# A change to a kernel

A Trainium2 kernel in raw Bass. Each change is traced through the code before it is run; then its result is given, and at the end why.

## The inputs

From the reference program:

~~~python
kernel_name = 'mk_adj_preln_d4_adj_r2_c4ac04'
~~~

The reference program's inputs, by name, type and shape:

~~~text
x: float32 [64, 128, 256]
adj: int32 [128, 128]
L0_gnn_Wq: float32 [256, 256]
L0_gnn_bq: float32 [256]
L0_gnn_Wk: float32 [256, 256]
L0_gnn_bk: float32 [256]
L0_gnn_Wv: float32 [256, 256]
L0_gnn_bv: float32 [256]
L0_gnn_Wo: float32 [256, 256]
L0_gnn_bo: float32 [256]
L1_gnn_W: float32 [256, 512]
L1_gnn_b: float32 [256]
L2_gnn_W_heads: float32 [4, 256, 256]
L2_gnn_a_heads: float32 [4, 512]
L2_gnn_W_out: float32 [1024, 256]
L2_gnn_a_out: float32 [512]
L2_gnn_w1: float32 [256, 256]
L2_gnn_b1: float32 [256]
L2_gnn_w2: float32 [256, 256]
L2_gnn_b2: float32 [256]
L2_gnn_ln_gamma: float32 [256]
L2_gnn_ln_beta: float32 [256]
L3_gnn_W: float32 [256, 128]
L3_gnn_a: float32 [2, 128, 1]
~~~

## The kernel

This version passes the check below. Parts that the changes do not touch are left out, as marked.

~~~python
import numpy as np
import concourse.bass as bass
from concourse import mybir
from contextlib import ExitStack
FP32 = mybir.dt.float32
BF16 = mybir.dt.bfloat16
F32R = mybir.dt.float32r
INT32 = mybir.dt.int32
ALU = mybir.AluOpType
ACT = mybir.ActivationFunctionType
AX = mybir.AxisListType
N = 128
D = 256
KC = D // N
G = 2
# ... lines 16 to 26 left out
    def group(self, lag):
        g = self.t - lag
        there = not isinstance(g, int) or 0 <= g < self.groups
        return there, g, (self.phase - lag) % 2
    def quarter(self, lag):
        return (self.phase - lag) % 4
def run_steps(eng, groups, step, turn=2, deepest=3, begun=-2):
    first = (max(deepest, begun - 1) + turn) // turn * turn
    for t in range(begun, first):
        step(Step(t, t % turn, groups))
    with eng.Fori(first // turn, (groups - 2) // turn) as i:
        for u in range(turn):
            step(Step(i * turn + u, u, groups))
    for t in range((groups - 2) // turn * turn, groups + deepest):
        step(Step(t, t % turn, groups))
# ... lines 42 to 49 left out
def positive(n):
    return not isinstance(n, int) or n > 0
def build_program(nc, x, adj, L0_gnn_Wq, L0_gnn_bq, L0_gnn_Wk, L0_gnn_bk, L0_gnn_Wv, L0_gnn_bv, L0_gnn_Wo,
# ... lines 53 to 55 left out
    B = x.shape[0]
    NG = B // G
# ... lines 58 to 61 left out
    with ctx:
        def sb(name, shape, dt=FP32):
            return ctx.enter_context(nc.sbuf_tensor(name, shape, dt))
        def sem(name):
            return ctx.enter_context(nc.semaphore(name))
        x_all = sb("x_all", [N, B, D])
# ... lines 68 to 78 left out
        low_rows = consts[:, N + 4:N + 5]
        head_rows = consts[:, N + 5:].rearrange("p (h n) -> p h n", h=H2)
        ident_bf = sb("ident_bf", [N, N], BF16)
# ... lines 82 to 88 stand in the diff
        edge = sb("edge", [N, N])
        deg = sb("deg", [N, 1])
        edges = sb("edges", [N, 1])
# ... lines 92 to 142 left out
        with ExitStack() as early:
# ... lines 144 to 147 left out
            wout = sb_early("wout", [N, H2 * KC, D + 2])
            prod = sb_early("prod", [N, H2 * D])
            with ExitStack() as layer0:
# ... lines 151 to 157 stand in the diff
                kT = sb_0("kT", [N, KC, G, N])
                v1 = sb_0("v1", [N, 2, G, H0, DH])
                rsumT = sb_0("rsumT", [N, KC, G, N])
# ... lines 161 to 172 stand in the diff
        wh_hi = sb("wh_hi", [N, KC, H2, D], F32R)
        wh_lo = sb("wh_lo", [N, KC, H2, D], F32R)
        wout_hi = sb("wout_hi", [N, H2 * KC, D + 2], F32R)
# ... lines 176 to 178 left out
        bank = [ctx.enter_context(nc.psum_tensor(f"bank{i}", [N, 512], FP32)) for i in range(8)]
# ... lines 180 to 199 left out
        weights_T = sem("weights_T")
        weights_dve = sem("weights_dve")
        weights_act = sem("weights_act")
        late_setup = sem("late_setup")
        out_stored = sem("out_stored")
        class Pre:
            def __init__(self, k):
# ... lines 207 to 209 left out
                self.bias = sem(f"bias{k}")
                self.x = sem(f"x_done{k}")
        pre = [Pre(k) for k in range(4)]
# ... lines 213 to 219 left out
        def pre_dve(dve, k, at):
# ... lines 221 to 226 left out
            if k == 3 or early(k, g):
                dve.wait_ge(pre[k - 1].x, g + 1)
# ... lines 229 to 231 left out
        def stats_written(dve, k, at):
            there, k, g, p = pre_group(k, at, -2)
            if there:
                dve.wait_ge(pre[k].stats, g * 2 + 1)
# ... lines 236 to 243 left out
        def pre_pool(pool, k, at):
# ... lines 245 to 249 left out
            if early(k, g):
                pool.wait_ge(pre[k - 1].h, NG + g - 1)
            elif positive(g - 1):
                pool.wait_ge(s.h, g - 1)
            nc.gpsimd.tensor_tensor(var_eps[:, p, :], mv[:, p, :, 1], eps_tile[:, :], ALU.add).then_inc(s.norm, 1)
# ... lines 255 to 257 left out
            nc.gpsimd.tensor_tensor(mean_rstd[:, p, :], mv[:, p, :, 0], rstd[:, p, :], ALU.mult).then_inc(s.norm, 1)
            pool.wait_ge(s.norm, g * 4 + 3)
            nc.gpsimd.tensor_tensor(shift[:, p, :], mean_rstd[:, p, :], minus_one[:, :], ALU.mult).then_inc(s.norm, 1)
        def pre_act(act, k, at, lag=-1):
            there, k, g, p = pre_group(k, at, lag)
            if not there:
                return
            s = pre[k]
            act.wait_ge(s.norm, g * 4 + 4)
            for c in range(G):
                last = nc.scalar.activation(h[:, p, c, :], x_all[:, bass.ds(g * G + c, 1), :].rearrange("p a d -> p (a d)"),
                                            ACT.Relu, bias=shift[:, p, c:c + 1], scale=rstd[:, p, c:c + 1])
            last.then_inc(s.h, 1)
        def x_group(g):
            return x_all[:, bass.ds(g * G, G), :]
        def bias_pool(pool, k, at, row):
# ... lines 274 to 276 left out
            pool.wait_ge(pre[k].h, g + 1)
            nc.gpsimd.tensor_tensor(x_group(g), x_group(g), row[:, :, :].broadcast_to([N, G, D]), ALU.add).then_inc(pre[k].bias, 1)
# ... lines 279 to 293 left out
        av_full = sem("av_full")
        rsum0_step = sem("rsum0_step")
        rT_full = sem("rT_full")
# ... lines 297 to 308 stand in the diff
        hT2 = sem("hT2")
        f_full = sem("f_full")
        lr_step = sem("lr_step")
# ... lines 312 to 369 left out
        for dst, src in ((degb_row, L1_gnn_b), (b2_row, L2_gnn_b2),
                         (gamma_row, L2_gnn_ln_gamma), (beta_row, L2_gnn_ln_beta)):
# ... lines 372 to 386 left out
        def _(sp):
            sp.dma_start(consts[:, 0:N + 5], shape_consts[:, 0:N + 5]).then_inc(ident_loaded, 16)
            sp.dma_start(x_group(0), x_d[:, 0:G, :]).then_inc(x_loaded[0], 16)
            for i, w in enumerate((L0_gnn_Wq, L0_gnn_Wk, L0_gnn_Wv, L0_gnn_Wo)):
                sp.dma_start(raw[:, i], w.rearrange("(c p) d -> p c d", p=N)).then_inc(w_loaded[i], 16)
            sp.dma_start(x_group(1), x_d[:, G:2 * G, :]).then_inc(x_loaded[1], 16)
            sp.dma_start(bo_row[:, 0, :], L0_gnn_bo.partition_broadcast(N)).then_inc(rows_loaded, 16)
            for p in range(2):
                sp.wait_ge(x_loaded[p], 16)
                sp.dma_start(x_group(2 + p), x_d[:, (2 + p) * G:(3 + p) * G, :]).then_inc(x_loaded[p], 16)
# ... lines 397 to 407 left out
        def _(pool):
# ... lines 409 to 422 left out
            if PHASES > 1:
                pool.wait_ge(late_setup, LATE_DONE)
                def step1(at):
# ... lines 426 to 428 left out
            if PHASES > 2:
                def step2(at):
# ... lines 431 to 433 left out
                    if there:
                        pool.wait_ge(y_step, g * 3 + 3)
                        nc.gpsimd.tensor_tensor(var_y[:, :], mv_y[:, :, 1], eps_tile[:, :], ALU.add).then_inc(y_norm, 1)
# ... lines 437 to 447 left out
        def _(dve):
# ... lines 449 to 454 left out
            def key_weights():
                dve.wait_ge(weights_T, 2)
                nc.vector.tensor_copy(wkT_hi[:, :, :], bank[5][:, :].rearrange("p (c o) -> p c o", c=2)).then_inc(weights_dve, 1)
                dve.wait_ge(weights_act, 1)
                low_weights(4, wqT_lo, wqT_hi)
            def low_weights(i, lo, hi):
                nc.vector.tensor_tensor(lo[:, :, :], bank[i][:, :].rearrange("p (c o) -> p c o", c=2), hi[:, :, :].bitcast(FP32),
                                        ALU.subtract).then_inc(weights_dve, 1)
            def other_weights():
                dve.wait_ge(weights_dve, 1)
                low_weights(5, wkT_lo, wkT_hi)
                dve.wait_ge(weights_act, 2)
# ... lines 467 to 475 left out
            def value_bias():
                dve.wait_ge(weights_T, 4)
                nc.vector.tensor_copy(woT[:, :, :], bank[7][:, :].rearrange("p (c o) -> p c o", c=2)).then_inc(weights_dve, 1)
# ... lines 479 to 485 left out
            def output_bias():
                dve.wait_ge(weights_T, 5)
# ... lines 488 to 505 left out
            def late_product(t):
# ... lines 507 to 509 left out
                if 2 * H2 <= j < 4 * H2:
                    k = slice(j % H2 * KC, (j % H2 + 1) * KC)
                    late(nc.vector.tensor_tensor(prod4, wout[:, k, 0:D], a_out_rows[:, j // H2 - 2:j // H2 - 1, :].broadcast_to([N, KC, D]), ALU.mult))
                if 4 * H2 <= j < 4 * H2 + 2:
                    s = j - 4 * H2
                    late(nc.vector.tensor_tensor(prod3, w3[:, :, 0:F3], a3_rows[:, s:s + 1, :].broadcast_to([N, KC, F3]), ALU.mult))
            def late_sum(t):
# ... lines 517 to 520 left out
                    late(nc.vector.reduce_sum(wout[:, j % H2 * KC:(j % H2 + 1) * KC, D + j // H2 - 2], prod4, AX.X))
                if 4 * H2 <= j < 4 * H2 + 2:
                    late(nc.vector.reduce_sum(w3[:, :, F3 + j - 4 * H2], prod3, AX.X))
# ... lines 524 to 535 stand in the diff
                def probs_T(r):
                    dve.wait_ge(pT0_full, gb * 4 + r + 1)
                    if positive(gb) and r == 1:
# ... lines 539 to 558 left out
                if b:
# ... lines 560 to 562 left out
                    nc.vector.reciprocal(rsum0[:, :, :], sum0[:, pb]).then_inc(rsum0_step, 1)
                moments_dve(0, at)
                if b:
                    dve.wait_ge(rsum0_step, gb * 2 + 1)
                    nc.vector.tensor_scalar(rwide0[:, :, :].rearrange("p i (r e) -> p (i r) e", e=DH),
                                            rsum0[:, :, :].rearrange("p i r -> p (i r)").unsqueeze(2).broadcast_to([N, 4 * 4, DH]),
                                            poison[:, :], None, ALU.add).then_inc(rsum0_step, 1)
                    probs_T(3)
                n, gn, _ = at.group(-1)
                if n:
                    dve.wait_ge(hT0_hi, gn + 1)
                    nc.vector.tensor_tensor(hT_lo[:, :, :, :], bank[0][:, :].rearrange("p (k c n) -> p k c n", k=KC, c=G),
                                            hT_hi[:, :, :, :].bitcast(FP32), ALU.subtract).then_inc(hT0_lo, 1)
# ... lines 576 to 584 left out
                if b:
# ... lines 586 to 589 left out
                    nc.vector.tensor_tensor(att0T[:, :, :, :], bank[2][:, :].rearrange("p (k c n) -> p k c n", k=KC, c=G),
                                            rsumT[:, :, :, :], ALU.mult).then_inc(aT_ready, 1)
                def top(r):
# ... lines 593 to 596 left out
                    nc.vector.tensor_scalar(negtop0[:, r, :], negtop0[:, r, :], float(DH) ** -0.5, None, ALU.mult).then_inc(top0_step, 1)
# ... lines 598 to 602 left out
                if b and isinstance(gb, int) and gb == NG - 1:
                    low_weights1()
                if b:
                    dve.wait_ge(o_full, gb + 1)
                    dve.wait_ge(pre[0].bias, gb + 1)
                    nc.vector.tensor_tensor(x_group(gb), bank[3][:, :].rearrange("p (c d) -> p c d", c=G), x_group(gb),
                                            ALU.add).then_inc(pre[0].x, 1)
# ... lines 610 to 643 stand in the diff
                o2, go, po = at.group(2)
                l, gl, pl = at.group(3)
                e, ge, pe_ = at.group(4)
                def elu_head(i):
                    dve.wait_ge(hd2_exp, gm * 4 + i + 1)
                    nc.vector.tensor_scalar(em[:, i % 2], em[:, i % 2], 1.0, -1.0, ALU.min, ALU.add).then_inc(hd2_elu, 1)
# ... lines 650 to 652 left out
                def low_head(i, gm):
                    dve.wait_ge(hd2_hi, gm * 4 + i + 1)
                    nc.vector.tensor_tensor(headsT_lo[:, i].rearrange("p k c n -> p k (c n)"), em[:, i % 2],
                                            headsT_hi[:, i].rearrange("p k c n -> p k (c n)").bitcast(FP32), ALU.subtract).then_inc(hd2_lo, 1)
                def soft(c):
                    dve.wait_ge(scores2, g * 2 + c + 1)
                    nc.vector.scalar_tensor_tensor(probs[:, c], probs[:, c], LEAK2, probs[:, c], ALU.mult, ALU.max).then_inc(soft2, 1)
                    dve.wait_ge(soft2, g * 4 + c * 2 + 1)
                    nc.vector.tensor_reduce(negtop2[:, c, :], probs[:, c], AX.X, ALU.max, negate=True).then_inc(soft2, 1)
                def normalise(c):
# ... lines 663 to 665 left out
                    nc.vector.tensor_tensor(probs[:, c], probs[:, c], rsum2[:, c, :].unsqueeze(2).broadcast_to([N, H2, N]),
                                            ALU.mult).then_inc(soft2n, 1)
# ... lines 668 to 672 left out
                if f:
                    dve.wait_ge(hT2_high, g + 1)
                    nc.vector.tensor_tensor(hT2_lo[:, :, :, :], bank[0][:, :].rearrange("p (k c n) -> p k c n", k=KC, c=G),
                                            hT2_hi[:, :, :, :].bitcast(FP32), ALU.subtract).then_inc(hT2, 1)
                if e:
                    dve.wait_ge(y_full, ge + 1)
                    if positive(ge):
                        dve.wait_ge(pre[2].x, ge)
                    nc.vector.tensor_tensor(y[:, :], bank[7][:, :].rearrange("p (c d) -> p c d", c=G),
                                            b2_row[:, :, :].broadcast_to([N, G, D]), ALU.add).then_inc(y_step, 1)
# ... lines 683 to 685 left out
                if f:
# ... lines 687 to 691 left out
                    nc.vector.scalar_tensor_tensor(f_part[:, :], f_high[:, :].bitcast(FP32), low_rows[0:64], bank[0][0:64, 0:N],
                                                   ALU.mult, ALU.add).then_inc(lr_step, 1)
                    dve.wait_ge(lr_step, g * 4 + 2)
                    nc.vector.tensor_scalar(left[:, :], f_part[:, :], left_mul[0:64], left_add[0:64], ALU.mult, ALU.add)
                    nc.vector.tensor_scalar(right_rows[:, :], f_part[:, :], right_mul[0:64], right_add[0:64],
                                            ALU.mult, ALU.add).then_inc(lr_step, 1)
                    dve.wait_ge(lr_step, g * 4 + 3)
                    nc.vector.tensor_tensor(right[:, :, :], right_rows[:, :].unsqueeze(1).broadcast_to([64, H2, N]),
                                            head_rows[0:64], ALU.mult).then_inc(lr_step, 1)
                    if not positive(g):
                        for half in range(2):
                            heads = slice(2 * half, 2 * half + 2)
                            dve.wait_ge(w_hi, 4 + half)
                            nc.vector.tensor_tensor(wh_lo[:, :, heads], wh[:, :, heads], wh_hi[:, :, heads].bitcast(FP32),
                                                    ALU.subtract).then_inc(w_lo, 1)
                if l:
                    dve.wait_ge(scores3, gl + 1)
                    nc.vector.scalar_tensor_tensor(t3[:, 0], t3[:, 0], LEAK2, t3[:, 0], ALU.mult, ALU.max).then_inc(top3, 1)
# ... lines 710 to 748 left out
                if l:
                    dve.wait_ge(at3_exp, gl + 1)
                    nc.vector.tensor_scalar(em3[:, :, :, :], em3[:, :, :, :], 1.0, -1.0, ALU.min, ALU.add).then_inc(at3_elu, 1)
# ... lines 752 to 759 left out
                    nc.vector.tensor_tensor(outT_lo[:, :, :, :], outT[:, :, :, :], outT_hi[:, :, :, :].bitcast(FP32),
                                            ALU.subtract).then_inc(outT_ready, 1)
# ... lines 762 to 771 left out
                if l:
# ... lines 773 to 775 left out
                    nc.vector.tensor_tensor(uT_lo[:, :, :, :], uT[:, :, :, :], uT_hi[:, :, :, :].bitcast(FP32),
                                            ALU.subtract).then_inc(u_ready, 1)
                if e:
# ... lines 779 to 785 left out
                    dve.wait_ge(pre[2].bias, ge + 1)
                    for c in range(G):
                        xs = x_all[:, bass.ds(ge * G + c, 1), :].rearrange("p a d -> p (a d)")
                        last = nc.vector.scalar_tensor_tensor(xs, y[:, c, :], rstd_y[:, c:c + 1], xs, ALU.mult, ALU.add)
                    last.then_inc(pre[2].x, 1)
# ... lines 791 to 793 left out
                if isinstance(at.t, int) and at.t == 0:
                    dve.wait_ge(w_hi, 6)
                    nc.vector.tensor_tensor(flat(wout_lo), flat(wout), flat(wout_hi).bitcast(FP32), ALU.subtract).then_inc(w_lo, 1)
            def step3(at):
                n, gn, _ = at.group(-1)
# ... lines 799 to 802 left out
                if e:
                    dve.wait_ge(at4_full, ge + 1)
                    if positive(ge):
                        dve.wait_ge(pre[3].x, ge)
                    nc.vector.reciprocal(rsum4_c[:, :], sum4[:, pe_, :]).then_inc(rsum4, 1)
                if m:
                    dve.wait_ge(h3_ready, gm + 1)
                    xs = x_all[:, bass.ds(gm * G, G), F3:D]
                    nc.vector.tensor_tensor(xs, xs, h3[:, at.quarter(1), :, 0:F3], ALU.add)
                stats_written(dve, 3, at)
                if e:
                    dve.wait_ge(rsum4, ge + 1)
                    for c in range(G):
                        xs = x_all[:, bass.ds(ge * G + c, 1), 0:F3].rearrange("p a d -> p (a d)")
                        last = nc.vector.scalar_tensor_tensor(xs, bank[4][:, c * F3:(c + 1) * F3], rsum4_c[:, c:c + 1], xs, ALU.mult, ALU.add)
                    last.then_inc(pre[3].x, 1)
                moments_dve(3, at)
                if m:
                    dve.wait_ge(scores4, gm + 1)
                    nc.vector.scalar_tensor_tensor(t4[:, pm], t4[:, pm], LEAK3, t4[:, pm], ALU.mult, ALU.max).then_inc(soft4, 1)
                    dve.wait_ge(soft4, gm * 3 + 1)
                    nc.vector.tensor_tensor(t4[:, pm], t4[:, pm], neg3[:, :].unsqueeze(1).broadcast_to([N, G, N]), ALU.add).then_inc(soft4, 1)
# ... lines 825 to 827 left out
                if n:
                    dve.wait_ge(hT3_full, gn + 1)
                    if positive(gn):
                        dve.wait_ge(w3_full, gn)
                    nc.vector.tensor_copy(hT[:, :, :, :], bank[0][:, :].rearrange("p (k c n) -> p k c n", k=KC, c=G)).then_inc(hT3, 1)
            run_steps(dve, NG, step2, deepest=4, begun=0)
            run_steps(dve, NG, step3, 4, begun=LAST_BEGUN)
        @block.scalar
# ... lines 836 to 845 stand in the diff
                def probs_T(r):
                    act.wait_ge(pT0_full, gb * 4 + r + 1)
                    if positive(gb) and r == 0:
                        act.wait_ge(av_full, gb)
                    nc.scalar.copy(probsT[:, r], bank[2][:, :].rearrange("p (k n) -> p k n", k=4)).then_inc(pT0_act, 1)
                def exp(r, g, p):
# ... lines 852 to 854 left out
                    for i in range(4):
                        last = nc.scalar.activation(probs[:, r, i, :], bank[4 + r][:, i * N:(i + 1) * N], ACT.Exp,
                                                    bias=negtop0[:, r, i:i + 1], scale=float(DH) ** -0.5,
# ... lines 858 to 873 left out
                n, gn, _ = at.group(-1)
                if f:
# ... lines 876 to 878 left out
                    nc.scalar.copy(v1[:, p, :, :, :].rearrange("p c h e -> p (c h e)"), bank[1][:, :]).then_inc(v_ready, 1)
                if b:
                    probs_T(2)
                if n:
                    if not positive(gn):
                        high_weights(2, wvT_hi)
                    act.wait_ge(hT0_full, gn + 1)
                    if positive(gn):
                        act.wait_ge(v_full, gn)
                    nc.scalar.copy(hT_hi[:, :, :, :], bank[0][:, :].rearrange("p (k c n) -> p k c n", k=KC, c=G)).then_inc(hT0_hi, 1)
                if b:
# ... lines 890 to 892 left out
                    nc.scalar.copy(rsumT[:, :, :, :], bank[3][:, :].rearrange("p (k c n) -> p k c n", k=KC, c=G)).then_inc(rT_ready, 1)
                if isinstance(at.t, int) and at.t == NG:
                    high_weights1()
                ahead, ga, _ = at.group(-2)
                if ahead and positive(ga - 1) or isinstance(ga, int) and NG <= ga < NG + 2:
                    act.wait_ge(hT0_full, ga - 1)
                pre_act(act, 0, at, -2)
# ... lines 900 to 902 left out
            def high_weights(i, dst):
                act.wait_ge(weights_T, i + 1)
                nc.scalar.copy(dst[:, :, :], bank[4 + i][:, :].rearrange("p (c o) -> p c o", c=2)).then_inc(weights_act, 1)
            act.dma_start(adj_i[:, :], adj).then_inc(adj_loaded, 16)
            for dst, src in ((bq_c, L0_gnn_bq), (bk_c, L0_gnn_bk), (bv_c, L0_gnn_bv), (b1_c, L2_gnn_b1)):
                act.dma_start(dst[:, :], src).then_inc(rows_loaded, 16)
            act.wait_ge(pool_setup, 1)
            nc.scalar.copy(warm[:, :], pow_half[:, :])
# ... lines 911 to 935 stand in the diff
                o2, go, po = at.group(2)
                l, gl, pl = at.group(3)
                def project_out(j):
                    act.wait_ge(whs_full, g * 4 + j + 1)
                    nc.scalar.copy(whs[:, p, j // 2, j % 2 * 2 * D:(j % 2 + 1) * 2 * D], bank[1 + j % 2][:, :]).then_inc(whs_ready, 1)
# ... lines 941 to 946 left out
                def high_head(i, gm):
# ... lines 948 to 950 left out
                    nc.scalar.copy(headsT_hi[:, i].rearrange("p k c n -> p k (c n)"), em[:, i % 2]).then_inc(hd2_hi, 1)
# ... lines 952 to 963 left out
                def probs_T(c):
# ... lines 965 to 967 left out
                    nc.scalar.copy(probsT[:, c], bank[3 + c][:, :].rearrange("p (h n) -> p h n", h=H2)).then_inc(pT2_ready, 1)
                if f:
                    act.wait_ge(hT2_full, g + 1)
                    nc.scalar.copy(hT2_hi[:, :, :, :], bank[0][:, :].rearrange("p (k c n) -> p k c n", k=KC, c=G)).then_inc(hT2_high, 1)
                    if not positive(g):
                        act.wait_ge(o1_full, NG)
                        for half in range(2):
                            heads = slice(2 * half, 2 * half + 2)
                            nc.scalar.copy(wh_hi[:, :, heads], wh[:, :, heads]).then_inc(w_hi, 1)
# ... lines 977 to 983 left out
                if l:
# ... lines 985 to 989 left out
                    for c in range(G):
                        last = nc.scalar.activation(t3[:, 0, c, :], bank[7][:, c * N:(c + 1) * N], ACT.Identity,
                                                    bias=wh2[:, pl, c, D:D + 1])
# ... lines 993 to 1012 left out
                if l:
# ... lines 1014 to 1016 left out
                    nc.scalar.copy(p3T[:, :, :], bank[7][:, 0:G * N].rearrange("p (c n) -> p c n", c=G)).then_inc(pT3_ready, 1)
# ... lines 1018 to 1035 left out
                n, gn, _ = at.group(-1)
                if n and positive(gn - 1):
                    act.wait_ge(hT2_full, gn - 1)
# ... lines 1039 to 1054 left out
                if isinstance(at.t, int) and at.t == 0:
                    nc.scalar.copy(flat(wout_hi), flat(wout)).then_inc(w_hi, 1)
                if o2:
# ... lines 1058 to 1060 left out
                    nc.scalar.copy(wh2[:, po, 0, :], bank[5][:, 0:D + 2]).then_inc(wh2_act, 1)
                last_stage_step(at, 6, step3)
            def step3(at):
# ... lines 1064 to 1066 left out
                if m:
# ... lines 1068 to 1070 left out
                    for c in range(G):
                        last = nc.scalar.activation(t4[:, pm, c, :], bank[2][:, c * N:(c + 1) * N], ACT.Identity,
                                                    bias=h3[:, at.quarter(1), c, F3:F3 + 1])
                    last.then_inc(scores4, 1)
                if l:
# ... lines 1076 to 1078 left out
                    nc.scalar.copy(p4T[:, :, :], bank[3][:, 0:G * N].rearrange("p (c n) -> p c n", c=G)).then_inc(pT4_ready, 1)
                if f:
# ... lines 1081 to 1083 left out
                    nc.scalar.copy(h3[:, at.quarter(0)], bank[1][:, 0:G * (F3 + 2)].rearrange("p (c d) -> p c d", c=G)).then_inc(h3_ready, 1)
                n, gn, _ = at.group(-1)
                if n and positive(gn - 1):
                    act.wait_ge(hT3_full, gn - 1)
# ... lines 1088 to 1099 left out
        def _(pe):
            pe.wait_ge(ident_loaded, 16)
            for i in range(4):
# ... lines 1103 to 1106 left out
                last.then_inc(weights_T, 1)
            def value_bias():
                pe.wait_ge(dve_setup, BV_DONE)
                pe.wait_ge(weights_dve, 5)
                for k in range(KC):
                    last = nc.tensor.matmul(bank[2][:, 0:D], bv_wide[:, k, :], woT[:, k, :], start=(k == 0), stop=(k == KC - 1))
                last.then_inc(weights_T, 1)
            def transpose_group(dst, src):
                for k in range(KC):
                    for c in range(G):
                        last = nc.tensor.transpose(dst[:, (k * G + c) * N:(k * G + c + 1) * N], src[:, c, k * N:(k + 1) * N], ident)
                return last
            def neighbours(dst, column, stop):
                for c in range(G):
                    last = nc.tensor.matmul(dst[:, c * N:(c + 1) * N], column[:, c, :].broadcast_to([N, N]), ident, is_transpose=True,
                                            start=c == 0 or stop, stop=stop)
                return last
# ... lines 1124 to 1133 stand in the diff
                f, g, p = at.group(0)
                b, gb, pb = at.group(1)
                def project_T(dst, w_hi, w_lo):
                    for o in range(KC):
                        for k in range(KC):
                            for w, src in ((w_hi, hT_hi), (w_lo, hT_hi), (w_hi, hT_lo)):
                                last = nc.tensor.matmul(dst[:, o * G * N:(o + 1) * G * N], w[:, k, o * N:(o + 1) * N],
                                                        src[:, k].rearrange("p c n -> p (c n)"),
                                                        start=(k == 0 and w is w_hi and src is hT_hi), stop=(k == KC - 1 and src is hT_lo))
# ... lines 1143 to 1149 left out
                def probs_T(r):
# ... lines 1151 to 1153 left out
                    if positive(gb) and r == 1:
                        pe.wait_ge(pre[0].x, gb)
# ... lines 1156 to 1162 left out
                if f:
# ... lines 1164 to 1166 left out
                    if not positive(g):
                        pe.wait_ge(weights_act, 1)
# ... lines 1169 to 1176 left out
                if f:
                    pe.wait_ge(q_ready, g + 1)
                    if not positive(g):
                        pe.wait_ge(weights_act, 2)
# ... lines 1181 to 1186 left out
                n, gn, pn = at.group(-1)
                if n:
                    pe.wait_ge(pre[0].h, gn + 1)
                    if positive(gn):
                        pe.wait_ge(k_ready, gn)
                    transpose_group(bank[0], h[:, pn]).then_inc(hT0_full, 1)
# ... lines 1193 to 1230 left out
                if b:
                    pe.wait_ge(aT_ready, gb + 1)
                    for c in range(G):
                        for k in range(KC):
                            last = nc.tensor.matmul(bank[3][:, c * D:(c + 1) * D], att0T[:, k, c, :], woT[:, k, :],
                                                    start=(k == 0), stop=(k == KC - 1))
# ... lines 1237 to 1275 stand in the diff
                o2, go, po = at.group(2)
                l, gl, pl = at.group(3)
                e, ge, pe_ = at.group(4)
                def features():
                    first = True
                    for c in range(G):
                        cols = slice((1 - c) * DH, (3 - c) * DH)
                        for k in range(KC):
                            for w, src in ((wf_hi, hT2_hi), (wf_lo, hT2_hi), (wf_hi, hT2_lo)):
                                last = nc.tensor.matmul(bank[0][0:2 * DH, 0:N], w[:, k, cols], src[:, k, c, :], start=first,
                                                        stop=(c == G - 1 and k == KC - 1 and src is hT2_lo))
# ... lines 1287 to 1332 left out
                def second_ffn():
                    pe.wait_ge(u_ready, ge * 2 + 2)
                    for c in range(G):
                        for k in range(KC):
                            for src, w in ((uT_hi, ffn2_hi), (uT_hi, ffn2_lo), (uT_lo, ffn2_hi)):
                                last = nc.tensor.matmul(bank[7][:, c * D:(c + 1) * D], src[:, k, c, :], w[:, k, :], start=False,
                                                        stop=(c == G - 1 and k == KC - 1 and src is uT_lo))
                    last.then_inc(y_full, 1)
                def scores():
# ... lines 1342 to 1347 stand in the diff
                        rows = slice(c * 32, (c + 1) * 32)
                        nc.tensor.matmul(bank[1 + c][:, :], left[rows, :], right[rows].rearrange("p h n -> p (h n)"),
                                         start=False, stop=True).then_inc(s2_full, 1)
# ... lines 1351 to 1369 left out
                def first_ffn():
                    pe.wait_ge(outT_ready, gl * 2 + 2)
                    for o in range(KC):
                        for k in range(KC):
                            for w, src in ((ffn1_hi, outT_hi), (ffn1_lo, outT_hi), (ffn1_hi, outT_lo)):
                                last = nc.tensor.matmul(bank[7][:, o * G * N:(o + 1) * G * N], w[:, k, o * N:(o + 1) * N],
                                                        src[:, k].rearrange("p c n -> p (c n)"),
                                                        start=(k == 0 and w is ffn1_hi and src is outT_hi), stop=(k == KC - 1 and src is outT_lo))
                    last.then_inc(u_full, 1)
                if f:
                    pe.wait_ge(pre[2].h, g + 1)
# ... lines 1381 to 1388 stand in the diff
                        if positive(gm):
                            pe.wait_ge(hd2_elu, gm * 8 - 2 + 2 * c)
# ... lines 1391 to 1438 left out
            def step3(at):
                n, gn, pn = at.group(-1)
# ... lines 1441 to 1464 left out
                if l:
                    pe.wait_ge(pT4_ready, gl + 1)
                    if positive(gl):
                        pe.wait_ge(pre[3].x, gl)
# ... lines 1469 to 1471 left out
                if n:
                    pe.wait_ge(pre[3].h, gn + 1)
                    if positive(gn):
                        pe.wait_ge(hT3, gn)
# ... lines 1476 to 1506 left out
~~~

## The check

Each version is built for the chip and then run in the instruction-level simulator with its race detector on. The run must end, and the outputs must be finite and agree with the reference within bounds. A version can fail by a data race, a semaphore race, a deadlock, NaN or inf, wrong values, a read of memory that it has not written, or a refusal by the build. The simulator fills memory that was never written with NaN and refuses most reads of bytes that still belong to an earlier tile.

## Change 1, to the kernel above

~~~diff
--- before.py
+++ after.py
@@ -82,7 +82,7 @@
         ones = sb("ones", [N, N])
         adj_i = sb("adj_i", [N, N], INT32)
         adj_f = sb("adj_f", [N, N])
-        adjT = sb("adjT", [N, N])
+        adjT_hi, adjT_lo = [sb(name, [N, N], F32R) for name in ("adjT_hi", "adjT_lo")]
         hide0 = sb("hide0", [N, 4, N], BF16)
         hide2 = sb("hide2", [N, 4, N], BF16)
         neg3 = sb("neg3", [N, N])
@@ -151,7 +151,6 @@
                 sb_0 = taker(layer0)
                 wqT_hi, wqT_lo, wkT_hi, wkT_lo, wvT_hi, wvT_lo = [
                     sb_0(f"w{w}T_{part}", [N, KC, D], F32R) for w in "qkv" for part in ("hi", "lo")]
-                woT = sb_0("woT", [N, KC, D])
                 hT_hi = sb_0("hT_hi", [N, KC, G, N], F32R)
                 hT_lo = sb_0("hT_lo", [N, KC, G, N], F32R)
                 qT = sb_0("qT", [N, KC, G, N])
@@ -161,12 +160,13 @@
                 att0T = sb_0("att0T", [N, KC, G, N])
                 rwide0 = sb_0("rwide0", [N, 4, 4 * DH])
                 bv_wide = sb_0("bv_wide", [N, KC, N])
+                woT = sb_0("woT", [N, KC, D])
             with ExitStack() as layer1:
                 sb_1 = taker(layer1)
-                w1T_hi = sb_1("w1T_hi", [N, 2 * KC, D], F32R)
-                w1T_lo = sb_1("w1T_lo", [N, 2 * KC, D], F32R)
-                hd = sb_1("hd", [N, 2, G, D])
-                hdT_hi, hdT_lo, ahT_hi, ahT_lo = [sb_1(name, [N, 2, KC, G, N], F32R) for name in ("hdT_hi", "hdT_lo", "ahT_hi", "ahT_lo")]
+                w1T_hi = sb_1("w1T_hi", [N, KC, 2 * D], F32R)
+                w1T_lo = sb_1("w1T_lo", [N, KC, 2 * D], F32R)
+                hT1_hi, hT1_lo = [sb_1(name, [N, 2, KC, G, N], F32R) for name in ("hT1_hi", "hT1_lo")]
+                mj_hi, mj_lo = [sb_1(name, [N, 2, G, D], F32R) for name in ("mj_hi", "mj_lo")]
         whs = sb("whs", [N, 2, G, H2 * D])
         headsT_hi = sb("headsT_hi", [N, H2, KC, G, N], F32R)
         headsT_lo = sb("headsT_lo", [N, H2, KC, G, N], F32R)
@@ -297,12 +297,14 @@
         rT_ready = sem("rT_ready")
         aT_ready = sem("aT_ready")
         o_full = sem("o_full")
-        hd_ready = sem("hd_ready")
-        hdT_full = sem("hdT_full")
+        hT1_full = sem("hT1_full")
+        hT1_high = sem("hT1_high")
+        hT1_low = sem("hT1_low")
         w1_lo = sem("w1_lo")
-        hdT_ready = [sem("hdT_hi_ready"), sem("hdT_lo_ready")]
-        ahT_full = sem("ahT_full")
-        ahT_ready = [sem("ahT_hi_ready"), sem("ahT_lo_ready")]
+        m1_full = sem("m1_full")
+        mj_high = sem("mj_high")
+        mj_low = sem("mj_low")
+        mi_added = sem("mi_added")
         o1_full = sem("o1_full")
         hT2_full = sem("hT2_full")
         hT2_high = sem("hT2_high")
@@ -524,12 +526,11 @@
                 if j == 4 * H2 + 2:
                     late(nc.vector.tensor_copy(wh_f[:, :, 2 * H2:4 * H2], wh_f[:, :, 0:2 * H2]))
             def low_weights1():
-                for i in range(2):
-                    dve.wait_ge(weights_act, 4 + i)
-                    nc.vector.tensor_tensor(w1T_lo[:, i * 2:i * 2 + 2, :], bank[4 + i][:, :].rearrange("p (c o) -> p c o", c=2),
-                                            w1T_hi[:, i * 2:i * 2 + 2, :].bitcast(FP32), ALU.subtract).then_inc(w1_lo, 1)
-                dve.wait_ge(pre[1].h, 1)
-                nc.vector.tensor_scalar(hd[:, 0], h[:, 0], deg[:, :], None, ALU.mult).then_inc(hd_ready, 1)
+                dve.wait_ge(weights_act, 3)
+                nc.vector.tensor_tensor(adjT_lo[:, :], bank[6][:, 0:N], adjT_hi[:, :].bitcast(FP32), ALU.subtract).then_inc(w1_lo, 1)
+                for k in range(KC):
+                    dve.wait_ge(weights_act, 4 + k)
+                    nc.vector.tensor_tensor(w1T_lo[:, k, :], bank[4 + k][:, :], w1T_hi[:, k, :].bitcast(FP32), ALU.subtract).then_inc(w1_lo, 1)
             def step0(at):
                 f, g, p = at.group(0)
                 b, gb, pb = at.group(1)
@@ -610,34 +611,45 @@
             run_steps(dve, NG, step0, deepest=LATE_FIRST + 4 * H2 + 3)
             assert late_count[0] == LATE_DONE
             def step1(at):
+                n, gn, pn = at.group(-1)
+                b, gb, pb = at.group(1)
+                z, gz, pz = at.group(2)
                 pre_dve(dve, 1, at)
-                f, g, p = at.group(0)
-                b, gb, pb = at.group(1)
                 stats_written(dve, 1, at)
-                if f:
-                    for ready, hi, lo, b0 in ((hdT_ready, hdT_hi, hdT_lo, 0), (ahT_ready, ahT_hi, ahT_lo, 2)):
-                        dve.wait_ge(ready[0], g + 1)
-                        nc.vector.tensor_tensor(lo[:, p], bank[b0 + p][:, :].rearrange("p (k c n) -> p k c n", k=KC, c=G),
-                                                hi[:, p].bitcast(FP32), ALU.subtract).then_inc(ready[1], 1)
+                if b:
+                    dve.wait_ge(m1_full, gb + 1)
+                    dve.wait_ge(pre[1].bias, gb + 1)
+                    for c in range(G):
+                        xs = x_all[:, bass.ds(gb * G + c, 1), :].rearrange("p a d -> p (a d)")
+                        last = nc.vector.scalar_tensor_tensor(xs, bank[4 + 2 * pb + c][:, 0:D], deg[:, :], xs, ALU.mult, ALU.add)
+                    last.then_inc(mi_added, 1)
                 moments_dve(1, at)
-                n, gn, pn = at.group(-1)
                 if n:
-                    dve.wait_ge(pre[1].h, gn + 1)
+                    dve.wait_ge(hT1_high, gn + 1)
                     if positive(gn - 1):
-                        dve.wait_ge(hdT_full, gn - 1)
-                    nc.vector.tensor_scalar(hd[:, pn], h[:, pn], deg[:, :], None, ALU.mult).then_inc(hd_ready, 1)
+                        dve.wait_ge(m1_full, gn - 1)
+                    nc.vector.tensor_tensor(hT1_lo[:, pn], bank[pn][:, :].rearrange("p (k c n) -> p k c n", k=KC, c=G),
+                                            hT1_hi[:, pn].bitcast(FP32), ALU.subtract).then_inc(hT1_low, 1)
+                if b:
+                    dve.wait_ge(mj_high, gb + 1)
+                    if positive(gb - 1):
+                        dve.wait_ge(o1_full, gb - 1)
+                    for c in range(G):
+                        last = nc.vector.tensor_tensor(mj_lo[:, pb, c, :], bank[4 + 2 * pb + c][:, D:2 * D], mj_hi[:, pb, c, :].bitcast(FP32),
+                                                       ALU.subtract)
+                    last.then_inc(mj_low, 1)
+                if z:
+                    dve.wait_ge(o1_full, gz + 1)
+                    dve.wait_ge(mi_added, gz + 1)
+                    nc.vector.tensor_tensor(x_group(gz), bank[2 + pz][:, :].rearrange("p (c d) -> p c d", c=G), x_group(gz),
+                                            ALU.add).then_inc(pre[1].x, 1)
                 if isinstance(at.t, int) and 1 <= at.t <= 3:
                     lo, w, hi = ((wf_lo[:, :, DH:2 * DH], wh_f[:, :, :], wf_hi[:, :, DH:2 * DH]), (flat(ffn1_lo), flat(ffn1), flat(ffn1_hi)),
                                  (flat(ffn2_lo), flat(ffn2), flat(ffn2_hi)))[at.t - 1]
                     dve.wait_ge(w_hi, at.t)
                     nc.vector.tensor_tensor(lo, w, hi.bitcast(FP32), ALU.subtract).then_inc(w_lo, 1)
-                if b:
-                    dve.wait_ge(o1_full, gb + 1)
-                    dve.wait_ge(pre[1].bias, gb + 1)
-                    nc.vector.tensor_tensor(x_group(gb), bank[4 + pb][:, :].rearrange("p (c d) -> p c d", c=G), x_group(gb),
-                                            ALU.add).then_inc(pre[1].x, 1)
             if PHASES > 1:
-                run_steps(dve, NG, step1, begun=0)
+                run_steps(dve, NG, step1, begun=-1)
             def step2(at):
                 f, g, p = at.group(0)
                 m, gm, pm = at.group(1)
@@ -836,10 +848,10 @@
         def _(act):
             def high_weights1():
                 act.wait_ge(weights_T, 6)
-                nc.scalar.copy(adjT[:, :], bank[6][:, 0:N]).then_inc(weights_act, 1)
-                for i in range(2):
-                    act.wait_ge(weights_T, 7 + i)
-                    nc.scalar.copy(w1T_hi[:, i * 2:i * 2 + 2, :], bank[4 + i][:, :].rearrange("p (c o) -> p c o", c=2)).then_inc(weights_act, 1)
+                nc.scalar.copy(adjT_hi[:, :], bank[6][:, 0:N]).then_inc(weights_act, 1)
+                for k in range(KC):
+                    act.wait_ge(weights_T, 7 + k)
+                    nc.scalar.copy(w1T_hi[:, k, :], bank[4 + k][:, :]).then_inc(weights_act, 1)
             def step0(at):
                 f, g, p = at.group(0)
                 b, gb, pb = at.group(1)
@@ -911,25 +923,31 @@
             high_weights(0, wqT_hi)
             run_steps(act, NG, step0)
             def step1(at):
-                f, g, p = at.group(0)
-                if f:
-                    act.wait_ge(hdT_full, g + 1)
-                    if positive(g - 1):
-                        act.wait_ge(o1_full, g - 1)
-                    nc.scalar.copy(hdT_hi[:, p], bank[p][:, :].rearrange("p (k c n) -> p k c n", k=KC, c=G)).then_inc(hdT_ready[0], 1)
-                    act.wait_ge(ahT_full, g + 1)
-                    nc.scalar.copy(ahT_hi[:, p], bank[2 + p][:, :].rearrange("p (k c n) -> p k c n", k=KC, c=G)).then_inc(ahT_ready[0], 1)
-                n, gn, _ = at.group(-1)
-                if n and positive(gn - 1) or isinstance(gn, int) and NG <= gn < NG + 2:
-                    act.wait_ge(ahT_full, gn - 1)
-                pre_act(act, 1, at)
+                n, gn, pn = at.group(-1)
+                b, gb, pb = at.group(1)
+                if n:
+                    act.wait_ge(hT1_full, gn + 1)
+                    if positive(gn - 1):
+                        act.wait_ge(m1_full, gn - 1)
+                    nc.scalar.copy(hT1_hi[:, pn], bank[pn][:, :].rearrange("p (k c n) -> p k c n", k=KC, c=G)).then_inc(hT1_high, 1)
+                if b:
+                    act.wait_ge(m1_full, gb + 1)
+                    if positive(gb - 1):
+                        act.wait_ge(o1_full, gb - 1)
+                    for c in range(G):
+                        last = nc.scalar.copy(mj_hi[:, pb, c, :], bank[4 + 2 * pb + c][:, D:2 * D])
+                    last.then_inc(mj_high, 1)
+                ahead, ga, _ = at.group(-2)
+                if ahead and positive(ga - 1) or isinstance(ga, int) and NG <= ga < NG + 2:
+                    act.wait_ge(hT1_full, ga - 1)
+                pre_act(act, 1, at, -2)
                 if isinstance(at.t, int) and 1 <= at.t <= 3:
                     if at.t == 1:
                         act.wait_ge(late_setup, LATE_DONE)
                     hi, w = ((wf_hi[:, :, DH:2 * DH], wh_f[:, :, :]), (flat(ffn1_hi), flat(ffn1)), (flat(ffn2_hi), flat(ffn2)))[at.t - 1]
                     nc.scalar.copy(hi, w).then_inc(w_hi, 1)
             if PHASES > 1:
-                run_steps(act, NG, step1, begun=0)
+                run_steps(act, NG, step1, begun=-1)
             def step2(at):
                 f, g, p = at.group(0)
                 m, gm, pm = at.group(1)
@@ -1124,10 +1142,10 @@
             def transpose_weights1():
                 pe.wait_ge(later_loads_done, LATER_LOADED)
                 nc.tensor.transpose(bank[6][:, 0:N], adj_f[:, :], ident).then_inc(weights_T, 1)
-                for i in range(2):
-                    for k in range(KC):
+                for k in range(KC):
+                    for i in range(2):
                         for c in range(KC):
-                            last = nc.tensor.transpose(bank[4 + i][:, (k * KC + c) * N:(k * KC + c + 1) * N],
+                            last = nc.tensor.transpose(bank[4 + k][:, (i * KC + c) * N:(i * KC + c + 1) * N],
                                                        raw1[:, c, (i * KC + k) * N:(i * KC + k + 1) * N], ident)
                     last.then_inc(weights_T, 1)
             def step0(at):
@@ -1237,39 +1255,39 @@
                     last.then_inc(o_full, 1)
             run_steps(pe, NG, step0)
             def step1(at):
+                n, gn, pn = at.group(-1)
                 f, g, p = at.group(0)
                 b, gb, pb = at.group(1)
-                if f:
-                    pe.wait_ge(hd_ready, g + 1)
+                if n:
+                    pe.wait_ge(pre[1].h, gn + 1)
+                    if positive(gn - 1):
+                        pe.wait_ge(hT1_low, gn - 1)
+                    transpose_group(bank[pn], h[:, pn]).then_inc(hT1_full, 1)
+                if f:
+                    pe.wait_ge(hT1_low, g + 1)
                     if positive(g - 1):
-                        pe.wait_ge(hdT_ready[1], g - 1)
-                    transpose_group(bank[p], hd[:, p]).then_inc(hdT_full, 1)
-                    if isinstance(g, int) and g == 1:
-                        pe.wait_ge(pre[0].x, NG)
-                    if positive(g - 1):
-                        pe.wait_ge(ahT_ready[1], g - 1)
-                    for k in range(KC):
-                        for c in range(G):
-                            last = nc.tensor.matmul(bank[2 + p][:, (k * G + c) * N:(k * G + c + 1) * N], h[:, p, c, k * N:(k + 1) * N],
-                                                    adjT[:, :], start=True, stop=True)
-                    last.then_inc(ahT_full, 1)
+                        pe.wait_ge(mj_low, g - 1)
+                        pe.wait_ge(mi_added, g - 1)
+                    for c in range(G):
+                        for k in range(KC):
+                            for src, w in ((hT1_hi, w1T_hi), (hT1_hi, w1T_lo), (hT1_lo, w1T_hi)):
+                                last = nc.tensor.matmul(bank[4 + 2 * p + c][:, :], src[:, p, k, c, :], w[:, k, :],
+                                                        start=(k == 0 and src is hT1_hi and w is w1T_hi), stop=(k == KC - 1 and src is hT1_lo))
+                    last.then_inc(m1_full, 1)
                 if b:
-                    pe.wait_ge(hdT_ready[1], gb + 1)
-                    pe.wait_ge(ahT_ready[1], gb + 1)
+                    pe.wait_ge(mj_low, gb + 1)
                     if positive(gb - 1):
                         pe.wait_ge(pre[1].x, gb - 1)
-                    for c in range(G):
-                        for k in range(2 * KC):
-                            src_hi, src_lo = (src[:, pb, k % KC, c, :] for src in ((hdT_hi, hdT_lo) if k < KC else (ahT_hi, ahT_lo)))
-                            o = bank[4 + pb][:, c * D:(c + 1) * D]
-                            nc.tensor.matmul(o, src_hi, w1T_hi[:, k, :], start=(k == 0), stop=False)
-                            nc.tensor.matmul(o, src_hi, w1T_lo[:, k, :], start=False, stop=False)
-                            last = nc.tensor.matmul(o, src_lo, w1T_hi[:, k, :], start=False, stop=(k == 2 * KC - 1))
+                    if isinstance(gb, int) and gb == 1:
+                        pe.wait_ge(pre[0].x, NG)
+                    for a, m in ((adjT_hi, mj_hi), (adjT_hi, mj_lo), (adjT_lo, mj_hi)):
+                        last = nc.tensor.matmul(bank[2 + pb][:, :], a[:, :], m[:, pb].rearrange("p c d -> p (c d)"),
+                                                start=(a is adjT_hi and m is mj_hi), stop=(a is adjT_lo))
                     last.then_inc(o1_full, 1)
             if PHASES > 1:
                 pe.wait_ge(weights_act, 5)
-                pe.wait_ge(w1_lo, 2)
-                run_steps(pe, NG, step1, begun=0)
+                pe.wait_ge(w1_lo, 3)
+                run_steps(pe, NG, step1, begun=-1)
             def step2(at):
                 f, g, p = at.group(0)
                 m, gm, pm = at.group(1)
@@ -1342,6 +1360,8 @@
                     pe.wait_ge(lr_step, g * 4 + 4)
                     if positive(g):
                         pe.wait_ge(whs_ready, g * 4)
+                    if not positive(g):
+                        pe.wait_ge(pre[1].x, NG)
                     for c in range(G):
                         nc.tensor.matmul(bank[1 + c][:, :], ident_bf[:, :], hide2[:, :, :], start=True, stop=False)
                     for c in range(G):
@@ -1381,8 +1401,6 @@
                     if positive(g):
                         pe.wait_ge(lr_step, g * 4)
                     transpose_group(bank[0], h[:, p]).then_inc(hT2_full, 1)
-                if m and isinstance(gm, int) and gm == 0:
-                    pe.wait_ge(pre[1].x, NG)
                 if m:
                     for c in range(G):
                         pe.wait_ge(soft2n, gm * 4 + c * 2 + 2)
~~~

### Trace

1. Hunks, in order.
 - `adjT` becomes `adjT_hi`, `adjT_lo` (F32R).
 - `woT` moves to the end of layer0. Layer1 becomes `w1T_*`, `hT1_*`, `mj_*`.
 - The semaphores `hd*` and `ah*` give way to `hT1_*`, `m1_full`, `mj_*`, `mi_added`.
 - `low_weights1` makes three low parts.
 - DVE `step1` has lags -1, 1, 2 and banks 0/1, 4–7, 2/3, with `begun=-1`.
 - ACT splits weights and activations; `pre_act` goes to lag -2.
 - PE regroups weight transposes, then does transposes (banks 0/1), m1 (banks 4–7) and o1 (banks 2/3).
 - In step2 the wait `pre[1].x, NG` moves from the head stage to `scores()`.

2. Algebra. Bank 4+k receives `raw1[:, c, (i * KC + k) * N...]` at column (i*2+c)*128. So `w1T[:, k, 0:256]` is the first half of the weight and 256:512 the second. m1 is hT1.T @ w1T: h·Wi in columns 0:256, h·Wj in 256:512. DVE adds deg·(h·Wi), and PE forms adjT.T @ mj = adj·(h·Wj). The old code computed (deg·h)·Wi + (adj·h)·Wj, which is equal. Each product keeps hi·hi, hi·lo and lo·hi. Output widths are 512 fp32, one bank; starts fall on the first product and stops on the last. The values agree.

3. Weight counters. `weights_T` gives 6 for adj, then 7 and 8. ACT waits 6, 7, 8 and raises `weights_act` to 3, 4, 5. DVE waits 3, 4, 5 and raises `w1_lo` to 3; PE waits for 5 and 3. Each low subtraction follows the ACT copy of its bank. No hd read of `h` is left, so dropping that wait leaves nothing unguarded.

4. Space and aliasing. Layer0 in new order is six weights of 2 KiB (12), hT_hi/lo (4), qT and kT (4), v1 (4), then rsumT and later ones, with woT last. Layer1 is 4+4+4+4+4+4 = 24 KiB, against 28 before, ending with v1 if the printed order is complete. Does a late step0 read of `woT` or `att0T` meet a layer1 write? Those lie beyond 24 KiB. `hT1_hi` covers wv, `hT1_lo` covers hT, `mj_*` cover q, k and v1; their first writes follow `hT1_full` or `m1_full`, signalled by PE after its step0 stream. TensorE matmuls complete in program order, as the Trainium skill's TensorE page states, so the reads are over. Growth outside is 512 bytes.

5. First trips. `begun=-1` gives phase 1 at t=-1, and lag -1 gives g=0, slot (1+1)%2=0. `first` is 4, so static trips are -1..3, then the loop. PE at -1: h≥1, transposes into bank 0, `hT1_full`=1. ACT copies, `hT1_high`=1; DVE subtracts, `hT1_low`=1. PE at 0: group 1 into bank 1, then m1 of group 0 into banks 4, 5. Could `pre_dve` at t=-1 repeat layer1's group 1? The filter `pre_group` is left out. The former `pre_act` at t=0 with lag -1 named the same k=1, g=1, already made ahead in step0, so the shared function had to skip it.

6. Middle trip t=10 for deadlock. PE transposes 11 (h≥12, by ACT at 9; `hT1_low`≥10), m1 of 10 (`hT1_low`≥11 by DVE at 9; `mj_low`, `mi_added`≥9), o1 of 9 (`mj_low`≥10, DVE at 10). ACT at 10 copies hT1 11, mj of 9, then h of 12 after pool normalisation from DVE's moments at 10. DVE at 10 adds mi of 9 (`bias`≥10), does moments, hT1_lo 11, mj_lo 9, z of 8 (`o1_full`≥9, PE at 9). No cycle appears. The bias wait now stands before moments; the lag in `bias_pool` is left out, so that is not settled, though h for group 9 was made at ACT's trip 7, earlier than before.

7. Slot reuse. `h` slot: ACT for group 12 waits `hT1_full`≥11, so group 10 is transposed; PE is the only reader left besides that. `hT1_hi/lo` of 11 wait `m1_full`≥10, so group 9 is consumed. `mj_*` of 9 wait `o1_full`≥8, so group 7 is consumed. Banks 4–7 wait on both `mj_low` and `mi_added`, and `mj_low` follows ACT's copy. Bank 2+pb waits `pre[1].x`≥gb-1. x itself: bias, then mi, then z, each behind a wait.

8. Do ACT's `mj_hi` copy and DVE's mi addition meet? Both wait only `m1_full`, and both read bank 4+2pb+c, at columns 256:512 and 0:256. Nothing orders the two reads. The Trainium skill's PSUM page says that two reads by different engines of one bank and quadrant collide on silicon. There is no write in the pair, so no byte can change under it; whether the simulator's detector counts read against read is not shown by these lines. This stays open as the main risk.

9. Boundaries. Step0 to step1: banks 0 and 1 follow `weights_act` 5 and `w1_lo` 3. Bank 3 at gb=1 waits `pre[0].x`≥NG. Bank 2 at gb=0 follows PE's own `aT_ready` wait. Bank 7 was last read by ACT's exp, before ACT's high_weights1 in its FIFO. Last trips: z for NG-1 runs at t=NG+1, inside the static tail ending NG+2. Layer2's early groups at t=NG-2 and NG-1 need `pre[1].x` 1 and 2, made at trips 2 and 3; step0's long static prologue implies a large NG.

10. Step2. Bank 0 is free, since PE has waited `hT1_low` for every group. Scores write banks 1 and 2, and bank 2 may still be read by z of NG-2; the new wait `pre[1].x, NG` stands ahead of those writes. DVE reaches that count without any step2 work from PE. ACT's `wh_hi` still waits `o1_full`≥NG.

11. Weighing. Counts, slots, aliasing and algebra close. The riskiest new access is the pair of unordered reads of banks 4–7; against later writes it is closed by `pe.wait_ge(mj_low, g - 1)` with `pe.wait_ge(mi_added, g - 1)`. As reads only, they are expected not to count as a race. The forecast is a pass, with a PSUM bank conflict as the chief alternative.

Verdict before the run: it passes the check (chance of passing: 64 in 100).

### Result

The version failed with a data race.

~~~text
PsumBankConflict: PSUM bank conflict (core 0): Activation READ(bank4) and the earlier DVE READ(bank4) both use PSUM bank 4, partitions 0-31, and nothing orders them: the earlier instruction is DVE instruction #754 and engine Activation is only synchronized with DVE instructions through #750.
Prior Instruction I-2537 : DVE TensorScalarPtr wait:S[bias1]>=1 out=[dt.float32@x_all_set:[[16384, 128], [1, 256]]] in=[dt.float32@bank4_set:[[512, 128], [1, 256]], dt.float32@deg_set:[[1, 128], [1, 1]], dt.float32@x_all_set:[[16384, 128], [1, 256]]] op0=AluOpType.mult reverse0=False op1=AluOpType.add reverse1=False apply_transpose=False is_tensor_scalar_addr=False is_scalar_tensor_tensor=True is_tensor_tensor_scan=False negate_second_output=False 
Current Instruction I-5245 : ACT TensorCopy wait:S[m1_full]>=1 out=[dt.float32r@mj_hi_set:[[1024, 128], [1, 256]]] in=[dt.float32@bank4_set+256:[[512, 128], [1, 256]]] 
~~~

## Trying a fix

Step 8 of the trace found this. DVE instruction #754 is the mi addition, reading bank 4 columns 0:256; ACT's `mj_hi` copy I-5245 reads columns 256:512 after only `m1_full` >= 1, knowing DVE through #750. The repair must order the reads: the addition follows DVE's `mj_high` wait.

~~~diff
--- before.py
+++ after.py
@@ -617,11 +617,4 @@
                 pre_dve(dve, 1, at)
                 stats_written(dve, 1, at)
-                if b:
-                    dve.wait_ge(m1_full, gb + 1)
-                    dve.wait_ge(pre[1].bias, gb + 1)
-                    for c in range(G):
-                        xs = x_all[:, bass.ds(gb * G + c, 1), :].rearrange("p a d -> p (a d)")
-                        last = nc.vector.scalar_tensor_tensor(xs, bank[4 + 2 * pb + c][:, 0:D], deg[:, :], xs, ALU.mult, ALU.add)
-                    last.then_inc(mi_added, 1)
                 moments_dve(1, at)
                 if n:
@@ -639,4 +632,10 @@
                                                        ALU.subtract)
                     last.then_inc(mj_low, 1)
+                    dve.wait_ge(m1_full, gb + 1)
+                    dve.wait_ge(pre[1].bias, gb + 1)
+                    for c in range(G):
+                        xs = x_all[:, bass.ds(gb * G + c, 1), :].rearrange("p a d -> p (a d)")
+                        last = nc.vector.scalar_tensor_tensor(xs, bank[4 + 2 * pb + c][:, 0:D], deg[:, :], xs, ALU.mult, ALU.add)
+                    last.then_inc(mi_added, 1)
                 if z:
                     dve.wait_ge(o1_full, gz + 1)
~~~

ACT raises `mj_high` after both bank copies, and DVE waits for it before `mj_lo` and then the addition, so the reads of banks 4 to 7 are ordered. No count changes; PE still waits for `mj_low` and `mi_added`. The bias wait again stands after the moments, as before the change, which lowers the deadlock risk. A hidden fault in left-out pre-stage lines, or at the step2 boundary, is the remaining risk. Chance of passing: 82 in 100.

The patched version passed the check.

The pass confirms that the detector now finds the readers of banks 4–7 ordered; the patched version was not run on a chip. The patch cures the fault with a real completion wait. It gives up DVE's freedom to add the mi part before ACT's copy. The repeated `m1_full` wait is redundant behind `mj_high`. That the moved bias wait lowers the deadlock risk leans on the left-out `bias_pool` lag, and no run tested it alone.

## Why change 1 failed

The deciding rule, on the Trainium skill's PSUM page, counts bank and quadrant, reads included, so disjoint columns do not help. Before the change, ACT and DVE shared banks 0–3 in `step1` only in the order given by `ready[0]`, and `bank[4 + pb]` was read by DVE alone. A chip would be exposed too: the page records ScalarE-read against VectorE-read raising `PSUM_COLLISION` on every measured execute.

The trace in hindsight. Step 8 found the exact pair and then mishandled it: "There is no write in the pair, so no byte can change under it". The PSUM page it cites offers no such comfort: colliding readers mostly get wrong data. The step left open whether the detector counts read against read. The printed check does not say, so that doubt was fair, but the page's rule was the better guide. Step 11 repeated the mistake with "As reads only, they are expected not to count as a race". The waits it named, `pe.wait_ge(mj_low, g - 1)` with `pe.wait_ge(mi_added, g - 1)`, order PE's next write after both reads and say nothing about the reads between themselves.

Step 8's "Both wait only `m1_full`" is also not exact: DVE waits for `pre[1].bias` too, and ACT for `o1_full` from group 2 on, but neither of these waits orders the pair. In the patched version `mj_high`, already waited on for `mj_lo`, does.

To carry over. When a change lets ScalarE and VectorE both read one PSUM bank after a single matmul signal, look for a wait, direct or by way of another engine, that orders one read after the other; disjoint columns and the absence of a write do not make the pair safe in the same quadrant.
